# A change to a kernel

A Trainium2 kernel in raw Bass for eight cores. Each change is traced through the code before it is run; then its result is given, and at the end why.

## The inputs

From the reference program:

~~~python
kernel_name = 'mk_conv_preact_d2_conv_nhwc192_0cebe4'
~~~

The reference program's inputs, by name, type and shape, before any split over the cores:

~~~text
x: float32 [64, 56, 56, 192]
L0_conv_qkv_w: float32 [192, 576]
L0_conv_qkv_b: float32 [576]
L0_conv_proj_w: float32 [192, 192]
L0_conv_proj_b: float32 [192]
L0_conv_rel_table: float32 [169, 6]
L1_conv_w: float32 [3, 3, 1, 192]
L1_conv_b: float32 [192]
~~~

## The kernel

This version passes the check below. Parts that the changes do not touch are left out, as marked.

~~~python
import concourse.bass as bass
from concourse import mybir
from contextlib import ExitStack
CORES = 8
BATCH, HH, WW, CH = 64, 56, 56, 192
IMAGES = BATCH // CORES
WS, SHIFT, HEADS = 7, 3, 6
HD = CH // HEADS
STRIPS = HH // WS
WIN = WW // WS
L = WS * WS
TOK = WIN * L
PIX = HH * WW
ALL = IMAGES * STRIPS
MAIN = 128
TAIL = CH - MAIN
WP = 64
WN = 50
NX = 3
GROUP = CH // 32
EPS = 1e-5
LAG_STATS, LAG_NORM, LAG_SCORES, LAG_OUT, LAG_PROJ, LAG_CONV, LAG_TAIL = -11, -1, 1, 2, 3, 14, 14
UNITS = HEADS // 2
PAIRS = WIN // 2
XW = 60
MAIN_ROWS = 59
# ... lines 27 to 33 stand in the diff
SHARES = 4
RING = 4
SCALE = float(HD) ** -0.5
def swin_conv_kernel(nc, x, wqkv, vecs, bias, mask, gavg, convw, ident_d, y_main, y_tail):
# ... lines 38 to 40 left out
    with ctx:
        def sb(name, shape, dt=f32):
            return ctx.enter_context(nc.sbuf_tensor(name, shape, dt))
        def sem(name):
            return ctx.enter_context(nc.semaphore(name))
        XS = PIX
        Xm = sb("Xm", [128, NX * XS])
# ... lines 48 to 58 left out
        V = sb("V", [128, 3, PAIRS, CH])
# ... lines 60 to 63 left out
        P = sb("P", [128, 2, UNITS * WIN * 64])
# ... lines 65 to 67 left out
        ym = sb("ym", [128, 2, (MAIN_STEP + 1) * WW])
        yt = sb("yt", [128, 2, TAIL_STEP * WW])
# ... lines 70 to 72 left out
        NW = 3 * CH
# ... lines 74 to 79 left out
        zeros = sb("zeros", [128, 2 * MAIN_ROWS])
        BM = sb("BM", [128, 2, UNITS, TOK])
# ... lines 82 to 84 left out
        ident = sb("ident", [128, 128])
# ... lines 86 to 97 left out
        avg = sb("avg", [128, 2, 2, 2])
# ... lines 99 to 101 left out
        mfill = sb("mfill", [128, 2])
        ms = sb("ms", [128, 2])
        mw = sb("mw", [128, 2])
        weff = sb("weff", [128, 2, 2, 9])
        b2 = sb("b2", [128, 2, 2])
        def bank(name, n=1):
            return ctx.enter_context(nc.psum_tensor(name, [128, n, 512], f32))
        psS, psC, psO, psR = bank("psS", 3), bank("psC"), bank("psO", 2), bank("psR", 2)
# ... lines 110 to 118 left out
        w_low = sem("w_low")
        bias_parts = sem("bias_parts")
        bias_ready = sem("bias_ready")
# ... lines 122 to 129 stand in the diff
        x_stats = sem("x_stats")
        normed = sem("normed")
        high = sem("high")
# ... lines 133 to 135 left out
        qk_out = sem("qk_out")
        v_out = sem("v_out")
# ... lines 138 to 147 left out
        pt_out = sem("pt_out")
# ... lines 149 to 152 left out
        resid = sem("resid")
# ... lines 154 to 156 left out
        taken = [sem("taken1"), sem("taken2")]
        gn = [sem("gn1"), sem("gn2")]
        fixed = sem("fixed")
        conv_m = sem("conv_m")
        conv_start = sem("conv_start")
        prods = sem("prods")
        conv_p = sem("conv_p")
        stored = [sem("stored0"), sem("stored1")]
        stored_t = [sem("stored_t0"), sem("stored_t1")]
        GN, GATHER = [6, 11], [3, 4]
        FIX = 12
        def upto(per, strip, part, last=ALL - 1):
            if strip < 0:
                return 0
            if strip > last:
                strip, part = last, per
            return strip * per + part
# ... lines 174 to 179 left out
        def xtail(n, r, p0=None, p1=None):
            p = 0 if r < STRIPS // 2 else 64
            p0, p1 = (p, p + 64) if p0 is None else (p0, p1)
            return Xt[p0:p1, bass.ds((n % NX) * (XS // 2) + r % (STRIPS // 2) * TOK, TOK)]
        def grid(buf, p0, p1, base, rows, r0, nr, c0, ncol):
            v = buf[p0:p1, bass.ds(base, rows * XW)]
            return v.rearrange("p (r c) -> p r c", c=XW)[:, r0:r0 + nr, c0:c0 + ncol]
        def x1main(n, r0, nr, c0, ncol):
            return grid(x1m, 0, 128, (n % 2) * (MAIN_ROWS * XW), MAIN_ROWS, r0, nr, c0, ncol)
        def x1tail(n, p0, p1, r0, nr, c0, ncol):
            return grid(x1t, p0, p1, (n % 2) * (TAIL_ROWS * XW), TAIL_ROWS, r0, nr, c0, ncol)
        def attended(tl):
            p1, c0 = (128, 0) if tl == 0 else (64, TOK // 2)
            return psO[0:p1, :, c0:c0 + TOK // 2].rearrange("p w (a i) -> p a w i", i=L)
        def by_pair(v):
            return v.rearrange("p (a w i) -> p a w i", w=2, i=L)
        def stage(t_img, r, lag):
            k = r - lag
# ... lines 198 to 205 stand in the diff
            return min(TAIL_STEP, TAIL_ROWS - 2 - q * TAIL_STEP)
        def product(q, i):
            return prod[:, i % RING, 0:tail_rows(q) * WW]
# ... lines 209 to 232 stand in the diff
                    slot(n, r)
        vq, vk, vv, vpj, vcv = (vec[:, i:i + 2] for i in (0, 2, 4, 6, 8))
        block = ctx.enter_context(nc.Block())
        @block.sync
        def _(sp):
            half, quarter = PIX // 2, 4 * TOK
            sp.dma_start(Xm[:, 0:quarter], x[0, 0:128, 0:quarter]).then_inc(x_first[0], 16)
            for p0, c0 in ((0, 0), (64, half)):
                sp.dma_start(Xt[p0:p0 + 64, 0:half], x[0, 128:192, c0:c0 + half]).then_inc(x_first[1], 16)
            sp.dma_start(Xm[:, quarter:PIX], x[0, 0:128, quarter:PIX]).then_inc(x_first[2], 16)
            def slot(n, r):
                m = n + 2
                if r == 2 and 1 <= m < IMAGES:
                    if m == 1:
                        sp.wait_ge(consts, 16 * CONSTS)
                    else:
                        sp.wait_ge(x_loaded, 48 * (m - 1))
# ... lines 250 to 261 stand in the diff
                                 yt[:, q % 2, 0:tail_rows(q) * WW]).then_inc(stored_t[q % 2], 16)
            def load(m):
                sp.dma_start(Xm[:, bass.ds((m % NX) * XS, PIX)], x[m, 0:128, :]).then_inc(x_loaded, 16)
                half = PIX // 2
                for p0, c0 in ((0, 0), (64, half)):
# ... lines 267 to 281 stand in the diff
            def mixed(out, wc, rhs_m, rhs_t, w_first):
                terms = ((wm[:, wc], rhs_m), (wth[:, wc], rhs_t), (wtl[:, wc], rhs_t))
                for i, (w, v) in enumerate(terms):
                    a, b = (w, v) if w_first else (v, w)
                    last = mm(out, a, b, start=(i == 0), stop=(i == 2))
                return last
            def fold():
                pe.wait_ge(consts, 16 * CONSTS)
                for tl, c0 in ((0, NW), (1, NW + 128)):
                    mm(psC[:, 0, ST0 + tl:ST0 + tl + 1], wm[:, c0:c0 + 128], vv[:, 0:1], start=True, stop=False)
                    last = mm(psC[:, 0, ST0 + tl:ST0 + tl + 1], wf[0:64, c0:c0 + 128], vv[0:64, 1:2], start=False, stop=True)
                last.then_inc(folded, 1)
            pe.wait_ge(groups_loaded, 16)
            pe.wait_ge(psum_clear, 1)
            def score(r, w, hd):
                q, k = (qt, kt) if hd in (3, 4) else (qm, km)
                p = 32 * (3 if hd == 5 else hd % 3)
                p0, c0 = 64 * (hd // 3), w * L
                return mm(psS[p0:p0 + L, hd % 3, c0:c0 + L], q[p:p + 32, r % 2, c0:c0 + L],
                          k[p:p + 32, r % 2, c0:c0 + L], start=True, stop=True)
            def scores(n, r):
# ... lines 303 to 306 left out
                for w in range(WIN):
                    done = score(r, w, 2)
# ... lines 309 to 316 left out
                for w in range(2, WIN):
                    done = score(r, w, 3)
                    if w == WIN - 1:
                        done.then_inc(s_done, 1)
                    done = score(r, w, 4)
# ... lines 322 to 336 left out
            def attend(n, r, u):
# ... lines 338 to 342 left out
                for pair in range(PAIRS):
                    for top in range(2):
                        hd = u + 3 * top
                        o0, c0 = 32 * (hd % 4), (hd // 4) * (TOK // 2) + pair * L
                        for w in range(2):
                            last = mm(psO[o0:o0 + 32, w, c0:c0 + L], V[64 * w:64 * w + L, g % 3, pair, 32 * hd:32 * hd + 32],
# ... lines 349 to 366 left out
            def values(n, r, i):
                g = gidx(n, r)
                pe.wait_ge(qk_out, upto(4, g, 2 * i + 2))
                for pr in range(2):
                    p = 2 * i + pr
                    last = mixed(psR[:, place(n, r, 3 + i), pr * CH:pr * CH + CH], slice(2 * CH, 3 * CH),
                                 windows(xn[:, r % 2, :], p), windows(xts[:, r % 2, :], p), False)
                last.then_inc(v_done, 1)
            def project(n, r, tl):
                g = gidx(n, r)
# ... lines 377 to 379 left out
                c0 = NW + 128 * tl
                mixed(psO[:, tl, 0:TOK], slice(c0, c0 + 128), om[:, :], ots[:, :], True).then_inc(proj_done, 1)
            def averages(k, n, i, b):
                src = t2[:, k, :] if i else mv[:, k, :, 0]
                if i:
                    pe.wait_ge(gn[k], upto(GN[k], n, 3, IMAGES - 1))
                else:
                    pe.wait_ge(gathered[k], upto(GATHER[k], n, GATHER[k], IMAGES - 1))
                pe.wait_ge(v_out, upto(2, gidx(*b) - 1, 2))
# ... lines 389 to 398 stand in the diff
                e1, e2 = stage(n, r, LAG_PROJ + 1), stage(n, r, LAG_PROJ + 2)
                if (n, r) == (-1, STRIPS - 1):
                    fold()
# ... lines 402 to 407 left out
                if live(*s):
                    scores(*s)
                if live(*e):
                    project(*e, 0)
                    project(*e, 1)
                if live(*b):
# ... lines 414 to 423 stand in the diff
                    averages(0, a1[0], 0, b)
                if closes(*a2):
                    averages(0, a2[0], 1, b)
                if live(*b):
                    qk(*b, 2)
                if live(*o):
# ... lines 430 to 457 stand in the diff
            act.dma_start(G[:, :, :], gavg).then_inc(groups_loaded, 16)
            for dst, src in ((vec[:, :], vecs), (wm[:, :], wqkv[0:128, :]),
                             (wf[0:64, :], wqkv[128:192, :]), (wf[64:128, :], wqkv[128:192, :]),
                             (b0[0:64, :, :], bias[0:64, 0:UNITS, :]), (b0[64:128, :, :], bias[64:128, UNITS:HEADS, :]),
                             (mk[:, :, 0, :], mask[:, :, 0, :]), (mk[0:64, :, 1, :], mask[64:128, :, 1, :]),
                             (mk[64:128, :, 1, :], mask[64:128, :, 1, :]), (cw[:, :, :], convw),
                             (ident[:, :], ident_d)):
                act.dma_start(dst, src).then_inc(consts, 16)
            def split_weights():
                act.wait_ge(consts, 16 * CONSTS)
                A(wth[:, :], wf, ACT.Copy).then_inc(w_high, 1)
            def take_averages(k, n, i, b):
                if live(*b):
                    act.wait_ge(qk_done, upto(3, gidx(*b), 3))
# ... lines 472 to 478 stand in the diff
                    act.wait_ge(gn[0], upto(GN[0], n, GN[0], IMAGES - 1))
                    if n:
                        act.wait_ge(x_loaded, 48 * n)
                if tl == 0:
                    act.wait_ge(v_done, upto(2, g - 2, 2))
                    A(tok(xn[:, r % 2, :]), wt(xmain(n, r)), ACT.Identity, scale=rs[:, 0, n % 2, 0:1],
                      bias=nb1[:, n % 2, 0:1]).then_inc(normed, 1)
                    return
                act.wait_ge(low_t, upto(1, g - 2, 1))
                p0 = 0 if r < STRIPS // 2 else 64
                A(wt(nt[:, r % 2, :]), wt(xtail(n, r)), ACT.Identity, scale=rs[p0:p0 + 64, 0, n % 2, 1:2],
                  bias=nb1[p0:p0 + 64, n % 2, 1:2]).then_inc(normed, 1)
            def split(n, r):
                g = gidx(n, r)
                act.wait_ge(normed, upto(2, g, 2))
                act.wait_ge(v_done, upto(2, g - 2, 2))
                A(tok(xts[0:64, r % 2, :]), wt(nt[:, r % 2, :]), ACT.Copy).then_inc(high, 1)
            def win50(v):
                return v.rearrange("p (w t) -> p w t", t=WN)[:, :, 0:L]
            def evacuate_qk(n, r, j):
# ... lines 499 to 502 left out
                if j == 0:
                    A(wt(qm[:, r % 2, :]), win50(psR[:, place(n, r, j), 0:WIN * WN]), ACT.Identity, scale=SCALE,
                      bias=bq[:, 0:1]).then_inc(qk_out, 1)
                elif j == 1:
                    A(wt(km[:, r % 2, :]), win50(psR[:, place(n, r, j), 0:WIN * WN]), ACT.Identity, bias=vk[:, 0:1]).then_inc(qk_out, 1)
                else:
                    A(wt(qt[:, r % 2, :]), win50(psR[0:64, place(n, r, j), 0:WIN * WN]), ACT.Identity, scale=SCALE,
                      bias=bq[0:64, 1:2]).then_inc(qk_out, 1)
                    A(wt(kt[:, r % 2, :]), win50(psR[64:128, place(n, r, j), 0:WIN * WN]), ACT.Identity,
                      bias=vec[64:128, 3:4]).then_inc(qk_out, 1)
# ... lines 513 to 519 left out
            def exponentials(n, r, u):
                g = gidx(n, r)
                act.wait_ge(centred, upto(3, g, u + 1))
                dst = P[:, r % 2, u * WIN * 64:(u + 1) * WIN * 64].rearrange("p (w j) -> p w j", j=64)[:, :, 0:L]
                A(dst, sT[:, u, :].rearrange("p (w j) -> p w j", j=L), ACT.Exp).then_inc(exped, 1)
            def evacuate_pt(n, r):
# ... lines 526 to 528 left out
                src = psS[:, :, :].rearrange("p u (s i) -> p (u s) i", i=64)[:, :, 0:L]
                A(PT[:, :, :].rearrange("p u (s i) -> p (u s) i", i=L), src, ACT.Copy).then_inc(pt_out, 1)
            def evacuate_o(n, r, tl):
                g = gidx(n, r)
                if tl == 0:
                    act.wait_ge(av_done, upto(3, g, 3))
                    act.wait_ge(proj_done, upto(2, g - 1, 2))
                    A(by_pair(om[:, :]), attended(0), ACT.Copy).then_inc(o_high, 1)
                    return
                A(by_pair(ots[0:64, :]), attended(1), ACT.Copy).then_inc(o_high, 1)
            def first_tap(n, r):
                g = gidx(n, r)
                if r == 0:
                    act.wait_ge(fixed, FIX * (n + 1))
                act.wait_ge(conv_m, 8 * g)
# ... lines 544 to 558 stand in the diff
                    if 8 * g + i >= RING:
                        act.wait_ge(conv_p, 8 * g + i - RING + 1)
                    tap = TAPS[1 + i]
                    A(product(q, i).rearrange("p (a b) -> p a b", b=WW), shifted(tap),
                      ACT.Copy, scale=weff[:, n % 2, 1, tap:tap + 1]).then_inc(prods, 1)
            def slot(n, r):
                s, o, b, c = stage(n, r, LAG_SCORES), stage(n, r, LAG_OUT), (n, r), stage(n, r, LAG_TAIL)
                m, cm = stage(n, r, LAG_NORM), stage(n, r, LAG_CONV)
                a1, a2 = stage(n, r, LAG_STATS + 1), stage(n, r, LAG_STATS + 2)
                e1, e2 = stage(n, r, LAG_PROJ + 1), stage(n, r, LAG_PROJ + 2)
                if (n, r) == (-1, STRIPS - 2):
                    split_weights()
# ... lines 571 to 584 stand in the diff
                if live(*b):
                    evacuate_qk(*b, 0)
                if live(*s):
                    exponentials(*s, 0)
                if live(*o):
                    evacuate_pt(*o)
                if live(*b):
                    evacuate_qk(*b, 1)
# ... lines 593 to 598 stand in the diff
                    take_averages(1, e2[0], 1, b)
                if closes(*a1):
                    take_averages(0, a1[0], 0, b)
                if closes(*a2):
                    take_averages(0, a2[0], 1, b)
                if live(*b):
                    evacuate_qk(*b, 2)
                if tail:
                    products(*c, c[1] % 2 * 2 + 1)
                if live(*o):
                    evacuate_o(*o, 0)
                    evacuate_o(*o, 1)
# ... lines 611 to 625 stand in the diff
            for buf in (xn[:, :, :], xts[:, :, :].bitcast(f32)):
                spare = buf.rearrange("p b (w t) -> p (b w) t", t=WP)[:, :, L:WP]
                nc.gpsimd.memset(spare, 0.0)
            for b in range(2):
                nc.gpsimd.memset(x1main(b, 54, 1, 0, XW), 0.0)
                nc.gpsimd.memset(x1tail(b, 0, 128, 26, 5, 0, XW), 0.0)
# ... lines 632 to 634 left out
            def tables():
                pool.wait_ge(consts, 16 * CONSTS)
                for row in range(2):
                    for u in range(UNITS):
                        TT(BM[:, row, u, 0:TOK - L].rearrange("p (w j) -> p w j", j=L),
                           b0[:, u, :].unsqueeze(1).to_broadcast([128, WIN - 1, L]),
                           mk[:, row, 0, :].unsqueeze(1).to_broadcast([128, WIN - 1, L]), ALU.add)
                    last = TT(BM[:, row, :, TOK - L:TOK], b0[:, :, :],
                              mk[:, row, 1, :].unsqueeze(1).to_broadcast([128, UNITS, L]), ALU.add)
                last.then_inc(bias_table, 1)
                pool.wait_ge(w_low, 1)
                pool.wait_ge(folded, 1)
                for b in range(2):
                    last = nc.gpsimd.memset(P[:, b, :].rearrange("p (s j) -> p s j", j=64)[:, :, L:64], 0.0)
                last.then_inc(p_clear, 1)
            def per_window(v):
                return v.unsqueeze(2).to_broadcast([128, WIN, L])
            def centre(n, r, u):
# ... lines 653 to 655 left out
                TT(v, v, per_window(mx[:, u, :]), ALU.subtract).then_inc(centred, 1)
            def normalise(n, r, u):
                g = gidx(n, r)
                pool.wait_ge(recip, upto(1, g, 1))
                v = P[:, r % 2, u * WIN * 64:(u + 1) * WIN * 64].rearrange("p (w j) -> p w j", j=64)[:, :, 0:L]
                TT(v, v, per_window(rc[:, u, :]), ALU.mult).then_inc(probs, 1)
            def low_tail(n, r):
                g = gidx(n, r)
                if g == 1:
                    pool.wait_ge(p_clear, 1)
                pool.wait_ge(high, upto(1, g, 1))
# ... lines 667 to 673 stand in the diff
                    if i:
                        pool.wait_ge(conv_p, 8 * g + i)
                    TT(acc, acc, product(q, i), ALU.add).then_inc(conv_p, 1)
            def after(k, n, done):
                pool.wait_ge(gn[k], upto(GN[k], n, done, IMAGES - 1))
            def second_moments(k, n):
                pool.wait_ge(taken[k], upto(2, n, 1, IMAGES - 1))
                TT(dv[:, k, :], mv[:, k, :, 0], avg[:, k, 0, :], ALU.add).then_inc(gn[k], 1)
                after(k, n, 1)
                TT(t2[:, k, :], dv[:, k, :], dv[:, k, :], ALU.mult).then_inc(gn[k], 1)
                after(k, n, 2)
                TT(t2[:, k, :], t2[:, k, :], mv[:, k, :, 1], ALU.add).then_inc(gn[k], 1)
            def inverse_deviations(k, n):
                pool.wait_ge(pool_ready, 1)
                pool.wait_ge(taken[k], upto(2, n, 2, IMAGES - 1))
                if k == 0:
                    pool.wait_ge(normed, upto(2, gidx(n - 2, STRIPS - 1), 2))
                TT(gve[:, k, :], avg[:, k, 1, :], eps[:, :], ALU.add).then_inc(gn[k], 1)
                after(k, n, 4)
                TT(rs[:, k, n % 2, :], gve[:, k, :], half[:, :], ALU.pow).then_inc(gn[k], 1)
# ... lines 694 to 714 left out
            def rows(n, R, C, fill, fixes, copy):
# ... lines 716 to 728 left out
                copy(x1tail(n, 64, 128, 30, 1, 0, XW), x1tail(n, 0, 64, 1, 1, 0, XW)).then_inc(fixed, 1)
                fixes(12)
            def pads(n, part):
                copy = nc.gpsimd.tensor_copy
                def fill(dst, rows, cols, tl, p0=0):
                    z = zeros[p0:128, 0:rows * cols].rearrange("p (r c) -> p r c", c=cols)
                    v = mfill[p0:128, tl:tl + 1].unsqueeze(2).to_broadcast([128 - p0, rows, cols])
                    TT(dst, z, v, ALU.subtract).then_inc(fixed, 1)
                def fixes(done):
                    pool.wait_ge(fixed, upto(FIX, n, done, IMAGES - 1))
                R, C = MAIN_ROWS, TAIL_ROWS
                if part:
                    return rows(n, R, C, fill, fixes, copy)
                after(1, n, 11)
                pool.wait_ge(resid, upto(4, gidx(n, STRIPS - 1), 4))
                copy(x1main(n, 1, R - 2, 1, 3), x1main(n, 1, R - 2, 57, 3)).then_inc(fixed, 1)
                copy(x1tail(n, 0, 128, 1, C - 2, 1, 3), x1tail(n, 0, 128, 1, C - 2, 57, 3)).then_inc(fixed, 1)
                fixes(1)
                fill(x1main(n, 0, R, 0, XW)[:, :, 0:58:57], R, 2, 0)
# ... lines 748 to 768 stand in the diff
                    normalise(*s, 1)
                    normalise(*s, 2)
                if live(*m):
# ... lines 772 to 777 stand in the diff
                    second_moments(0, a1[0])
                if closes(*a2):
# ... lines 780 to 790 stand in the diff
            v_.memset(zeros[:, :], 0.0)
            v_.memset(psS[:, :, 0:WIN * L], 0.0).then_inc(psum_clear, 1)
            dve.wait_ge(psum_clear, 1)
            def setup():
                dve.wait_ge(pool_ready, 1)
                dve.wait_ge(w_high, 1)
                v_.tensor_tensor(wtl[:, :], wf, wth[:, :].bitcast(f32), ALU.subtract).then_inc(w_low, 1)
                v_.tensor_scalar(bq[:, :], vq, SCALE, None, ALU.mult).then_inc(bias_ready, 1)
                v_.reduce_sum(wsum[:, :], cw[:, :, :], AX.X).then_inc(bias_ready, 1)
            def setup_projection():
                dve.wait_ge(folded, 1)
                v_.tensor_tensor(bp[:, :], psC[:, 0, ST0:ST0 + 2], vpj, ALU.add).then_inc(bias_parts, 1)
                dve.wait_ge(bias_parts, 1)
                v_.tensor_tensor(bpc[:, :], bp[:, :], vcv, ALU.add).then_inc(bias_ready, 1)
# ... lines 805 to 834 left out
            def sums(n, r):
                g = gidx(n, r)
                dve.wait_ge(exped, upto(3, g, 3))
                src = P[:, r % 2, :].rearrange("p (s j) -> p s j", j=64)[:, :, 0:L]
# ... lines 839 to 876 left out
            def x1_statistics(n, r, tail):
# ... lines 878 to 880 left out
                r0 = WS * r
                pad = r == STRIPS - 1
                p0 = 0 if r < STRIPS // 2 else 64
                row = 1 + r0 - (HALF if p0 else 0)
# ... lines 885 to 906 left out
            def convolve(n, r, i):
                g = gidx(n, r)
                acc = psC[:, 0, 0:main_rows(r) * WW].rearrange("p (a b) -> p a b", b=WW)
                tap = TAPS[i]
                v = x1main(n, MAIN_STEP * r + tap // 3, main_rows(r), tap % 3, WW)
                out = acc
                if i == 1:
                    dve.wait_ge(conv_start, g + 1)
                else:
                    dve.wait_ge(conv_m, 8 * g + i - 1)
                if i == 8:
                    out = ym[:, r % 2, 0:main_rows(r) * WW].rearrange("p (a b) -> p a b", b=WW)
                    if g >= 2:
                        dve.wait_ge(stored[r % 2], 16 * (g // 2))
                v_.scalar_tensor_tensor(out=out, in0=v, scalar=weff[:, n % 2, 0, tap:tap + 1], in1=acc,
                                        op0=ALU.mult, op1=ALU.add).then_inc(conv_m, 1)
            def slot(n, r):
                s, o, e = stage(n, r, LAG_SCORES), stage(n, r, LAG_OUT), stage(n, r, LAG_PROJ)
                a, c = stage(n, r, LAG_STATS), stage(n, r, LAG_CONV)
                if (n, r) == (-1, STRIPS - 2):
# ... lines 927 to 940 stand in the diff
                    residual(*e, 1)
                if conv:
                    convolve(*c, 2)
                if live(*e):
                    x1_statistics(*e, 0)
                if conv:
                    convolve(*c, 3)
                if live(*e):
                    x1_statistics(*e, 1)
                if closes(*e):
                    norm_gather(1, e[0])
                if conv:
                    convolve(*c, 4)
# ... lines 954 to 959 left out
                if conv:
                    convolve(*c, 6)
                if live(*a) and a[0] != 1:
                    x_statistics(*a, 0)
                    x_statistics(*a, 1)
                if n == 0 and 1 <= r <= STRIPS // 2:
# ... lines 966 to 968 left out
                if conv:
                    convolve(*c, 7)
                if live(*o):
                    o_lows(*o)
                if conv:
# ... lines 974 to 985 stand in the diff
    import numpy as _np
    import concourse.bacc as _bacc
# ... lines 988 to 991 left out
    xw = _np.ascontiguousarray(xs.reshape(BATCH, STRIPS, WS, WIN, WS, CH).transpose(0, 5, 1, 3, 2, 4)
                               ).reshape(CORES, IMAGES, CH, PIX)
# ... lines 994 to 1010 left out
    bias = _np.zeros((128, HEADS, L), f)
# ... lines 1012 to 1015 left out
    for row in range(2):
# ... lines 1017 to 1027 left out
    ident = _np.eye(128, dtype=f)
# ... lines 1029 to 1039 left out
    ym = _np.concatenate([_np.asarray(core["out_0"]) for core in r.results]).reshape(BATCH, 128, 57, WW)
    yt = _np.concatenate([_np.asarray(core["out_1"]) for core in r.results]).reshape(BATCH, 2, TAIL, 29, WW)
    main = _np.concatenate([ym[:, :, 54:], ym[:, :, :53]], axis=2)
    tail = _np.concatenate([yt[:, 1, :, 26:], yt[:, 0, :, :28], yt[:, 1, :, :25]], axis=2)
    y = _np.concatenate([main, tail], axis=1).transpose(0, 2, 3, 1)
    return _np.ascontiguousarray(y)
~~~

## The check

Each version is built for the chip and then run in the instruction-level simulator with its race detector on. The run must end, and the outputs must be finite and agree with the reference within bounds. A version can fail by a data race, a semaphore race, a deadlock, NaN or inf, wrong values, a read of memory that it has not written, or a refusal by the build. The simulator fills memory that was never written with NaN and refuses most reads of bytes that still belong to an earlier tile.

## Change 1, to the kernel above

~~~diff
--- before.py
+++ after.py
@@ -27,7 +27,8 @@
 HALF = 28
 TAIL_ROWS = 31
 TAPS = (4, 0, 1, 2, 3, 5, 6, 7, 8)
-MAIN_DRAIN, TAIL_DRAIN = 6, 2
+EARLY_MAIN, EARLY_TAIL = 3, 1
+PIECES, LAST_TAIL = 4, 2
 CONSTS = 11
 MAIN_STEP, TAIL_STEP = WS, 8
 STEPS = STRIPS // 2
@@ -122,8 +123,10 @@
         folded = sem("folded")
         p_clear = sem("p_clear")
         bias_table = sem("bias_table")
-        diag_main = sem("diag_main")
-        diag_tail = sem("diag_tail")
+        diag_early = sem("diag_early")
+        diag_late = sem("diag_late")
+        edges_main = sem("edges_main")
+        edges_tail = sem("edges_tail")
         drain_conv = sem("drain_conv")
         drain_out = sem("drain_out")
         drain_stored = sem("drain_stored")
@@ -198,8 +201,10 @@
             return t_img + k // STRIPS, k % STRIPS
         def live(n, r):
             return 0 <= n < IMAGES
-        def streamed(n, r, until):
-            return live(n, r) and not (n == IMAGES - 1 and r >= until)
+        def main_streamed(n, r):
+            return 0 <= n < IMAGES - 1 and not (n == IMAGES - 2 and r >= EARLY_MAIN)
+        def tail_streamed(n, r):
+            return 0 <= n < IMAGES - 1 and not (n == IMAGES - 2 and r >= 2 * EARLY_TAIL)
         def main_rows(q):
             return MAIN_STEP + (q == STRIPS - 1)
         def tail_rows(q):
@@ -209,24 +214,36 @@
         def step(n, r):
             return n * STEPS + r // 2
         LAST_STEP = IMAGES * STEPS - 1
+        def made(n, r):
+            return step(n, r) - (STEPS - EARLY_TAIL if n == IMAGES - 1 else 0)
+        STRIPS_DONE = (IMAGES - 2) * STRIPS + EARLY_MAIN
         def closes(n, r):
             return r == STRIPS - 1 and live(n, r)
         def place(n, r, k):
             return (5 * gidx(n, r) + k) % 2
         def gidx(n, r):
             return n * STRIPS + r
-        def parts(first, end, banks):
-            return [(r, min(8, end - r), bank) for r, bank in zip(range(first, end, 8), banks)]
-        drain_main = parts(MAIN_DRAIN * MAIN_STEP, MAIN_ROWS - 2, [psS[:, 1, :], psS[:, 2, :], psR[:, 1, :]])
-        drain_tail = parts(TAIL_DRAIN * TAIL_STEP, TAIL_ROWS - 2, [psR[:, 0, :], psO[:, 0, :]])
-        drain_list = [(False, *d) for d in drain_main] + [(True, *d) for d in drain_tail]
-        diag_at, drain_at = (IMAGES - 3) % NX * XS, (IMAGES - 2) % NX * XS
-        def drain_y(k):
-            base = drain_at + sum(d[2] for d in drain_list[:k]) * WW
-            return Xm[:, base:base + drain_list[k][2] * WW]
-        def diagonal(is_tail, tap):
-            base = diag_at + (9 * is_tail + tap) * 128
+        EARLY = [(IMAGES - 2, False, MAIN_STEP * r, main_rows(r)) for r in range(EARLY_MAIN, STRIPS)]
+        EARLY += [(IMAGES - 2, True, TAIL_STEP * q, tail_rows(q)) for q in range(EARLY_TAIL, STEPS)]
+        EARLY = EARLY[:5] + [EARLY[7], EARLY[5], EARLY[6]]
+        LATE = [(IMAGES - 1, False, r0, min(8, MAIN_ROWS - 2 - r0)) for r0 in range(PIECES * MAIN_STEP, MAIN_ROWS - 2, 8)]
+        LATE += [(IMAGES - 1, True, TAIL_STEP * q, tail_rows(q)) for q in range(LAST_TAIL, STEPS)]
+        JOBS = EARLY + LATE
+        def job_bank(k):
+            return psR[:, k % 2, 0:JOBS[k][3] * WW]
+        def job_y(k):
+            img, is_tail, row, nrows = JOBS[k]
+            if img == IMAGES - 1:
+                base = (IMAGES - 1) % NX * XS + sum(j[3] for j in JOBS[len(EARLY):k]) * WW
+                return Xm[:, base:base + nrows * WW]
+            if is_tail:
+                return yt[:, row // TAIL_STEP % 2, 0:nrows * WW]
+            return ym[:, row // MAIN_STEP % 2, 0:nrows * WW]
+        def diagonal(img, is_tail, tap):
+            base = (img - 1) % NX * XS + (9 * is_tail + tap) * 128
             return Xm[:, base:base + 128]
+        def piece_bank(p):
+            return psC[:, 0, 0:MAIN_STEP * WW] if p == 0 else psS[:, p - 1, 0:MAIN_STEP * WW]
         def schedule(slot):
             for n in range(-2, IMAGES + 2):
                 for r in range(STRIPS):
@@ -250,12 +267,12 @@
                     sp.wait_ge(resid, upto(4, gidx(m - NX, STRIPS - 1), 4))
                     load(m)
                 cn, cr = stage(n, r, LAG_CONV)
-                if streamed(cn, cr, MAIN_DRAIN):
+                if main_streamed(cn, cr):
                     sp.wait_ge(conv_m, 8 * (gidx(cn, cr) + 1))
                     sp.dma_start(y_main[cn, :, cr * MAIN_STEP * WW:(cr * MAIN_STEP + main_rows(cr)) * WW],
                                  ym[:, cr % 2, 0:main_rows(cr) * WW]).then_inc(stored[cr % 2], 16)
                 cn, cr = stage(n, r, LAG_TAIL)
-                if cr % 2 and streamed(cn, cr, 2 * TAIL_DRAIN):
+                if cr % 2 and tail_streamed(cn, cr):
                     q = cr // 2
                     sp.wait_ge(conv_p, 8 * (step(cn, cr) + 1))
                     sp.dma_start(y_tail[cn, :, q * TAIL_STEP * WW:(q * TAIL_STEP + tail_rows(q)) * WW],
@@ -267,15 +284,36 @@
                     sp.dma_start(Xt[p0:p0 + 64, bass.ds((m % NX) * half, half)],
                                  x[m, 128:192, c0:c0 + half]).then_inc(x_loaded, 16)
             schedule(slot)
-            for k, (is_tail, row, rows, _) in enumerate(drain_list):
+            def store_job(k):
+                img, is_tail, row, nrows = JOBS[k]
                 sp.wait_ge(drain_out, k + 1)
-                dst = (y_tail if is_tail else y_main)[IMAGES - 1, :, row * WW:(row + rows) * WW]
-                sp.dma_start(dst, drain_y(k)).then_inc(drain_stored, 16)
+                dst = (y_tail if is_tail else y_main)[img, :, row * WW:(row + nrows) * WW]
+                if img == IMAGES - 1:
+                    done = drain_stored
+                else:
+                    done = stored_t[row // TAIL_STEP % 2] if is_tail else stored[row // MAIN_STEP % 2]
+                sp.dma_start(dst, job_y(k)).then_inc(done, 16)
+            def store_pieces(pair):
+                for p in (2 * pair, 2 * pair + 1):
+                    sp.wait_ge(conv_m, 8 * STRIPS_DONE + 16 * pair + 15 + p % 2)
+                    sp.dma_start(y_main[IMAGES - 1, :, p * MAIN_STEP * WW:(p + 1) * MAIN_STEP * WW],
+                                 ym[:, p % 2, 0:MAIN_STEP * WW]).then_inc(stored[p % 2], 16)
+            def store_step(q):
+                sp.wait_ge(conv_p, 8 * (made(IMAGES - 1, 2 * q) + 1))
+                sp.dma_start(y_tail[IMAGES - 1, :, q * TAIL_STEP * WW:(q * TAIL_STEP + tail_rows(q)) * WW],
+                             yt[:, q % 2, 0:tail_rows(q) * WW]).then_inc(stored_t[q % 2], 16)
+            for k in range(len(EARLY) + 2):
+                store_job(k)
+            store_pieces(0)
+            store_step(0)
+            for k in range(len(EARLY) + 2, len(JOBS)):
+                store_job(k)
+            store_pieces(1)
+            store_step(1)
             for b in range(2):
-                for sems, steps_done in ((stored, (IMAGES - 1) * STRIPS + MAIN_DRAIN),
-                                         (stored_t, (IMAGES - 1) * STEPS + TAIL_DRAIN)):
-                    sp.wait_ge(sems[b], 16 * len(range(b, steps_done, 2)))
-            sp.wait_ge(drain_stored, 16 * len(drain_list))
+                for sems, count in ((stored, (IMAGES - 1) * STRIPS + PIECES), (stored_t, (IMAGES - 1) * STEPS + LAST_TAIL)):
+                    sp.wait_ge(sems[b], 16 * len(range(b, count, 2)))
+            sp.wait_ge(drain_stored, 16 * len(LATE))
         @block.tensor
         def _(pe):
             mm = nc.tensor.matmul
@@ -389,10 +427,35 @@
                 pe.wait_ge(qk_out, upto(4, gidx(*b), 1))
                 for tl in range(2):
                     c0 = ST0 + 8 * k + 4 * i + tl
-                    p = psR[:, place(*b, 2), c0:c0 + 1]
+                    p = psR[:, place(*b, 2), c0:c0 + 1] if live(*b) else psO[:, 0, c0:c0 + 1]
                     mm(p, G[:, 0, 128 * tl:128 * tl + 128], src[:, 0:1], start=True, stop=False)
                     last = mm(p, G[:, 1, 128 * tl:128 * tl + 128], src[:, 1:2], start=False, stop=True)
                 last.then_inc(averaged[k], 1)
+            def convolve(k):
+                img, is_tail, row, nrows = JOBS[k]
+                if k == 0:
+                    pe.wait_ge(v_out, 2 * ALL)
+                    pe.wait_ge(qk_out, 4 * ALL)
+                    pe.wait_ge(fixed, FIX * (IMAGES - 1))
+                    pe.wait_ge(diag_early, 9)
+                if (img, is_tail) == (IMAGES - 2, True):
+                    pe.wait_ge(diag_early, 18)
+                if k == len(EARLY):
+                    pe.wait_ge(edges_main, 5)
+                if (img, is_tail) == (IMAGES - 1, True):
+                    pe.wait_ge(edges_tail, 7)
+                    pe.wait_ge(diag_late, 18)
+                if k >= 2:
+                    pe.wait_ge(drain_out, k - 1)
+                for i, tap in enumerate(TAPS):
+                    if k == len(EARLY):
+                        pe.wait_ge(diag_late, i + 1)
+                    if is_tail:
+                        v = x1tail(img, 0, 128, row + tap // 3, nrows, tap % 3, WW)
+                    else:
+                        v = x1main(img, row + tap // 3, nrows, tap % 3, WW)
+                    done = mm(job_bank(k), diagonal(img, is_tail, tap), v, start=(i == 0), stop=(i == 8))
+                done.then_inc(drain_conv, 1)
             def slot(n, r):
                 s, o, e, b = stage(n, r, LAG_SCORES), stage(n, r, LAG_OUT), stage(n, r, LAG_PROJ), (n, r)
                 a1, a2 = stage(n, r, LAG_STATS + 1), stage(n, r, LAG_STATS + 2)
@@ -414,10 +477,14 @@
                     qk(*b, 0)
                 if live(*o):
                     transpose_probs(*o)
+                if n == IMAGES and r < 3:
+                    convolve(2 * r)
                 if live(*b):
                     qk(*b, 1)
                 if closes(*e1):
                     averages(1, e1[0], 0, b)
+                if n == IMAGES and r == 3:
+                    convolve(5)
                 if closes(*e2):
                     averages(1, e2[0], 1, b)
                 if closes(*a1):
@@ -430,28 +497,14 @@
                     attend(*o, 0)
                     attend(*o, 1)
                     attend(*o, 2)
+                if n == IMAGES and r < 2:
+                    convolve(2 * r + 1)
                 if live(*b):
                     values(*b, 0)
                     values(*b, 1)
             schedule(slot)
-            last_image = IMAGES - 1
-            pe.wait_ge(fixed, FIX * IMAGES)
-            pe.wait_ge(v_out, 2 * ALL)
-            pe.wait_ge(pt_out, ALL)
-            pe.wait_ge(resid, 4 * ALL)
-            pe.wait_ge(taken[1], 2 * IMAGES)
-            for k, (is_tail, row, rows, out) in enumerate(drain_list):
-                if k == len(drain_main):
-                    pe.wait_ge(diag_tail, 9)
-                for i, tap in enumerate(TAPS):
-                    if k == 0:
-                        pe.wait_ge(diag_main, i + 1)
-                    if is_tail:
-                        v = x1tail(last_image, 0, 128, row + tap // 3, rows, tap % 3, WW)
-                    else:
-                        v = x1main(last_image, row + tap // 3, rows, tap % 3, WW)
-                    done = mm(out[:, 0:rows * WW], diagonal(is_tail, tap), v, start=(i == 0), stop=(i == 8))
-                done.then_inc(drain_conv, 1)
+            for k in range(6, len(JOBS)):
+                convolve(k)
         @block.scalar
         def _(act):
             A = nc.scalar.activation
@@ -472,7 +525,8 @@
                 act.wait_ge(averaged[k], upto(2, n, i + 1, IMAGES - 1))
                 act.wait_ge(gn[k], upto(GN[k], n - 1, GN[k], IMAGES - 1))
                 c0 = ST0 + 8 * k + 4 * i
-                A(avg[:, k, i, :], psR[:, place(*b, 2), c0:c0 + 2], ACT.Copy, scale=1.0 if i else -1.0).then_inc(taken[k], 1)
+                src = psR[:, place(*b, 2), c0:c0 + 2] if live(*b) else psO[:, 0, c0:c0 + 2]
+                A(avg[:, k, i, :], src, ACT.Copy, scale=1.0 if i else -1.0).then_inc(taken[k], 1)
             def normalise(n, r, tl):
                 g = gidx(n, r)
                 if r == 0 and tl == 0:
@@ -544,15 +598,27 @@
                 y = psC[:, 0, 0:main_rows(r) * WW].rearrange("p (a b) -> p a b", b=WW)
                 A(y, x1main(n, MAIN_STEP * r + TAPS[0] // 3, main_rows(r), TAPS[0] % 3, WW), ACT.Identity,
                   scale=weff[:, n % 2, 0, TAPS[0]:TAPS[0] + 1], bias=b2[:, n % 2, 0:1]).then_inc(conv_start, 1)
+            def first_tap_of_piece(p):
+                if p == 0:
+                    act.wait_ge(edges_main, 5)
+                    act.wait_ge(gn[1], GN[1] * IMAGES)
+                    act.wait_ge(conv_m, 8 * STRIPS_DONE)
+                    act.wait_ge(pt_out, ALL)
+                n = IMAGES - 1
+                y = piece_bank(p).rearrange("p (a b) -> p a b", b=WW)
+                A(y, x1main(n, MAIN_STEP * p + TAPS[0] // 3, MAIN_STEP, TAPS[0] % 3, WW), ACT.Identity,
+                  scale=weff[:, n % 2, 0, TAPS[0]:TAPS[0] + 1], bias=b2[:, n % 2, 0:1]).then_inc(conv_start, 1)
             def products(n, r, share):
-                q, g = r // 2, step(n, r)
+                q, g = r // 2, made(n, r)
                 def shifted(tap):
                     return x1tail(n, 0, 128, TAIL_STEP * q + tap // 3, tail_rows(q), tap % 3, WW)
-                if share == 0 and q == 0:
+                if share == 0 and q == 0 and n < IMAGES - 1:
                     act.wait_ge(fixed, FIX * (n + 1))
+                if share == 0 and q == 0 and n == IMAGES - 1:
+                    act.wait_ge(edges_tail, 7)
                 if share == 0:
                     if g >= 2:
-                        act.wait_ge(stored_t[q % 2], 16 * (g // 2))
+                        act.wait_ge(stored_t[q % 2], 16 * (step(n, r) // 2))
                     A(yt[:, q % 2, 0:tail_rows(q) * WW].rearrange("p (a b) -> p a b", b=WW), shifted(TAPS[0]),
                       ACT.Identity, scale=weff[:, n % 2, 1, TAPS[0]:TAPS[0] + 1], bias=b2[:, n % 2, 1:2]).then_inc(prods, 1)
                 for i in (2 * share, 2 * share + 1):
@@ -571,14 +637,14 @@
                 if (n, r) == (0, 0):
                     act.wait_ge(bias_ready, 3)
                     act.wait_ge(pool_ready, 1)
-                if c == (IMAGES - 1, 0):
-                    main_diagonals()
-                tail = streamed(*c, 2 * TAIL_DRAIN)
+                if n == IMAGES and r in (1, 2, 3):
+                    evict_job((1, 3, 4)[r - 1])
+                tail = tail_streamed(*c)
                 if live(*m):
                     normalise(*m, 0)
                     normalise(*m, 1)
                     split(*m)
-                if streamed(*cm, MAIN_DRAIN):
+                if main_streamed(*cm):
                     first_tap(*cm)
                 if tail:
                     products(*c, c[1] % 2 * 2 + 0)
@@ -593,6 +659,10 @@
                 if live(*s):
                     exponentials(*s, 1)
                     exponentials(*s, 2)
+                if n == IMAGES and r < 2:
+                    evict_job(2 * r)
+                if n == IMAGES and r == 4:
+                    evict_job(5)
                 if closes(*e1):
                     take_averages(1, e1[0], 0, b)
                 if closes(*e2):
@@ -611,15 +681,57 @@
                 if live(*b):
                     evacuate_v(*b, 0)
                     evacuate_v(*b, 1)
-            def main_diagonals():
-                act.wait_ge(gn[1], GN[1] * IMAGES)
-                for i, tap in enumerate(TAPS):
-                    A(diagonal(False, tap), ident[:, :], ACT.Copy, scale=weff[:, (IMAGES - 1) % 2, 0, tap:tap + 1]).then_inc(diag_main, 1)
+                if (n, r) == (IMAGES - 1, 6):
+                    diagonals(IMAGES - 2, False, 0, 4)
+                if (n, r) == (IMAGES - 1, 7):
+                    diagonals(IMAGES - 2, False, 4, 9)
+                if (n, r) == (IMAGES, 0):
+                    diagonals(IMAGES - 2, True, 0, 9)
+            def diagonals(img, is_tail, a0, a1):
+                sem_ = diag_late if img == IMAGES - 1 else diag_early
+                if a0 == 0:
+                    act.wait_ge(gn[1], GN[1] * (img + 1))
+                    act.wait_ge(resid, upto(4, gidx(img - 1, STRIPS - 1), 4))
+                for tap in TAPS[a0:a1]:
+                    A(diagonal(img, is_tail, tap), ident[:, :], ACT.Copy,
+                      scale=weff[:, img % 2, int(is_tail), tap:tap + 1]).then_inc(sem_, 1)
+            def evict_job(k):
+                img, is_tail, row, nrows = JOBS[k]
+                act.wait_ge(drain_conv, k + 1)
+                if img == IMAGES - 2 and is_tail:
+                    act.wait_ge(conv_p, 8 * (made(img, 0) + EARLY_TAIL))
+                    act.wait_ge(stored_t[row // TAIL_STEP % 2], 16 * (step(img, 2 * (row // TAIL_STEP)) // 2))
+                elif img == IMAGES - 2:
+                    act.wait_ge(conv_m, 8 * STRIPS_DONE)
+                    act.wait_ge(stored[row // MAIN_STEP % 2], 16 * (gidx(img, row // MAIN_STEP) // 2))
+                else:
+                    act.wait_ge(resid, 4 * ALL)
+                A(job_y(k), job_bank(k), ACT.Identity,
+                  bias=b2[:, img % 2, int(is_tail):int(is_tail) + 1]).then_inc(drain_out, 1)
             schedule(slot)
-            for k, (is_tail, _, rows, out) in enumerate(drain_list):
-                act.wait_ge(drain_conv, k + 1)
-                A(drain_y(k), out[:, 0:rows * WW], ACT.Identity,
-                  bias=b2[:, (IMAGES - 1) % 2, int(is_tail):int(is_tail) + 1]).then_inc(drain_out, 1)
+            last = IMAGES - 1
+            first_tap_of_piece(0)
+            first_tap_of_piece(1)
+            evict_job(6)
+            diagonals(last, False, 0, 9)
+            evict_job(7)
+            products(last, 0, 0)
+            first_tap_of_piece(2)
+            first_tap_of_piece(3)
+            products(last, 0, 1)
+            evict_job(8)
+            diagonals(last, True, 0, 9)
+            products(last, 0, 2)
+            evict_job(9)
+            products(last, 0, 3)
+            evict_job(10)
+            products(last, 2, 0)
+            evict_job(11)
+            products(last, 2, 1)
+            evict_job(12)
+            products(last, 2, 2)
+            products(last, 2, 3)
+            evict_job(13)
         @block.gpsimd
         def _(pool):
             TT = nc.gpsimd.tensor_tensor
@@ -667,7 +779,7 @@
                 TT(tok(xts[64:128, r % 2, :]), wt(nt[:, r % 2, :]), tok(xts[0:64, r % 2, :].bitcast(f32)), ALU.subtract).then_inc(low_t, 1)
                 pool.wait_ge(low_t, upto(1, g, 1))
             def add_products(n, r, share):
-                q, g = r // 2, step(n, r)
+                q, g = r // 2, made(n, r)
                 acc = yt[:, q % 2, 0:tail_rows(q) * WW]
                 for i in (2 * share, 2 * share + 1):
                     pool.wait_ge(prods, 9 * g + i + 2)
@@ -748,21 +860,41 @@
                 fixes(2)
                 fill(x1tail(n, 0, 128, 0, C, 0, XW)[:, :, 0:58:57], C, 2, 1)
                 fixes(4)
+            def tail_columns():
+                n = IMAGES - 1
+                pool.wait_ge(resid, 4 * ALL)
+                nc.gpsimd.tensor_copy(x1tail(n, 0, 128, 1, TAIL_ROWS - 2, 1, 3),
+                                      x1tail(n, 0, 128, 1, TAIL_ROWS - 2, 57, 3)).then_inc(edges_tail, 1)
+            def tail_edges():
+                n, copy = IMAGES - 1, nc.gpsimd.tensor_copy
+                def fill(dst, p0, rows, cols):
+                    z = zeros[p0:128, 0:rows * cols].rearrange("p (r c) -> p r c", c=cols)
+                    v = mfill[p0:128, 1:2].unsqueeze(2).to_broadcast([128 - p0, rows, cols])
+                    TT(dst, z, v, ALU.subtract).then_inc(edges_tail, 1)
+                pool.wait_ge(edges_tail, 1)
+                fill(x1tail(n, 0, 128, 0, TAIL_ROWS, 0, XW)[:, :, 0:58:57], 0, TAIL_ROWS, 2)
+                pool.wait_ge(edges_tail, 2)
+                fill(x1tail(n, 64, 128, 26, 1, 0, XW), 64, 1, XW)
+                pool.wait_ge(edges_tail, 3)
+                copy(x1tail(n, 0, 64, 0, 1, 0, XW), x1tail(n, 64, 128, 29, 1, 0, XW)).then_inc(edges_tail, 1)
+                copy(x1tail(n, 0, 64, 29, 1, 0, XW), x1tail(n, 64, 128, 1, 1, 0, XW)).then_inc(edges_tail, 1)
+                copy(x1tail(n, 64, 128, 0, 1, 0, XW), x1tail(n, 0, 64, 28, 1, 0, XW)).then_inc(edges_tail, 1)
+                copy(x1tail(n, 64, 128, 30, 1, 0, XW), x1tail(n, 0, 64, 1, 1, 0, XW)).then_inc(edges_tail, 1)
             def slot(n, r):
                 s, m, c = stage(n, r, LAG_SCORES), stage(n, r, LAG_NORM), stage(n, r, LAG_TAIL)
                 a1, a2 = stage(n, r, LAG_STATS + 1), stage(n, r, LAG_STATS + 2)
                 e1, e2, e3 = (stage(n, r, LAG_PROJ + k) for k in (1, 2, 3))
                 c1 = stage(n, r, LAG_TAIL + 1)
-                tail = streamed(*c, 2 * TAIL_DRAIN)
+                tail = tail_streamed(*c)
                 if live(*s):
                     centre(*s, 0)
                     centre(*s, 1)
                     centre(*s, 2)
-                if streamed(*c1, 2 * TAIL_DRAIN):
+                if tail_streamed(*c1):
                     add_products(*c1, c1[1] % 2 * 2 + 1)
                 if tail:
                     add_products(*c, c[1] % 2 * 2 + 0)
-                if closes(*e3):
+                if closes(*e3) and e3[0] < IMAGES - 1:
                     pads(e3[0], 0)
                 if live(*s):
                     normalise(*s, 0)
@@ -772,6 +904,8 @@
                     if live(*s):
                         pool.wait_ge(probs, upto(3, gidx(*s), 3))
                     low_tail(*m)
+                if e1 == (IMAGES - 1, STRIPS - 1):
+                    tail_columns()
                 if closes(*e1):
                     second_moments(1, e1[0])
                 if closes(*a1):
@@ -780,11 +914,15 @@
                     input_norm(a2[0])
                 if closes(*e2):
                     conv_weights(e2[0])
-                if closes(*e3):
+                if closes(*e3) and e3[0] < IMAGES - 1:
                     pads(e3[0], 1)
                 if (n, r) == (-1, STRIPS - 1):
                     tables()
             schedule(slot)
+            tail_edges()
+            for q in range(LAST_TAIL):
+                for share in range(SHARES):
+                    add_products(IMAGES - 1, 2 * q, share)
         @block.vector
         def _(dve):
             v_ = nc.vector
@@ -927,14 +1065,12 @@
                     setup()
                 if (n, r) == (-1, STRIPS - 1):
                     setup_projection()
-                conv = streamed(*c, MAIN_DRAIN)
+                conv = main_streamed(*c)
                 if live(*s):
                     add_bias(*s)
                     maxima(*s)
                 if live(*e):
                     residual(*e, 0)
-                if c == (IMAGES - 1, 0):
-                    tail_diagonals()
                 if conv:
                     convolve(*c, 1)
                 if live(*e):
@@ -974,12 +1110,44 @@
                     convolve(*c, 8)
                 if closes(*a):
                     norm_gather(0, a[0])
-            def tail_diagonals():
-                dve.wait_ge(gn[1], GN[1] * IMAGES)
-                for tap in range(9):
-                    v_.tensor_scalar(diagonal(True, tap), ident[:, :], weff[:, (IMAGES - 1) % 2, 1, tap:tap + 1], None,
-                                     ALU.mult).then_inc(diag_tail, 1)
+            def main_edges():
+                n, copy = IMAGES - 1, v_.tensor_copy
+                def fill(dst, rows, cols):
+                    z = zeros[:, 0:rows * cols].rearrange("p (r c) -> p r c", c=cols)
+                    v = mfill[:, 0:1].unsqueeze(2).to_broadcast([128, rows, cols])
+                    v_.tensor_tensor(dst, z, v, ALU.subtract).then_inc(edges_main, 1)
+                dve.wait_ge(resid, 4 * ALL)
+                copy(x1main(n, 1, MAIN_ROWS - 2, 1, 3), x1main(n, 1, MAIN_ROWS - 2, 57, 3)).then_inc(edges_main, 1)
+                dve.wait_ge(gn[1], GN[1] * (IMAGES - 1) + 6)
+                dve.wait_ge(edges_main, 1)
+                fill(x1main(n, 0, MAIN_ROWS, 0, XW)[:, :, 0:58:57], MAIN_ROWS, 2)
+                dve.wait_ge(edges_main, 2)
+                fill(x1main(n, 54, 1, 0, XW), 1, XW)
+                dve.wait_ge(edges_main, 3)
+                copy(x1main(n, 0, 1, 0, XW), x1main(n, MAIN_ROWS - 2, 1, 0, XW)).then_inc(edges_main, 1)
+                copy(x1main(n, MAIN_ROWS - 1, 1, 0, XW), x1main(n, 1, 1, 0, XW)).then_inc(edges_main, 1)
+            def convolve_pair(pair):
+                n, base = IMAGES - 1, 8 * STRIPS_DONE + 16 * pair
+                for i in range(1, 9):
+                    for p in (2 * pair, 2 * pair + 1):
+                        k = 2 * (i - 1) + p % 2
+                        acc = piece_bank(p).rearrange("p (a b) -> p a b", b=WW)
+                        out = acc
+                        if i == 1:
+                            dve.wait_ge(conv_start, STRIPS_DONE + p + 1)
+                        else:
+                            dve.wait_ge(conv_m, base + k - 1)
+                        if i == 8:
+                            out = ym[:, p % 2, 0:MAIN_STEP * WW].rearrange("p (a b) -> p a b", b=WW)
+                            dve.wait_ge(stored[p % 2], 16 * ((gidx(n, 0) + p) // 2))
+                        tap = TAPS[i]
+                        v_.scalar_tensor_tensor(out=out, in0=x1main(n, MAIN_STEP * p + tap // 3, MAIN_STEP, tap % 3, WW),
+                                                scalar=weff[:, n % 2, 0, tap:tap + 1], in1=acc,
+                                                op0=ALU.mult, op1=ALU.add).then_inc(conv_m, 1)
             schedule(slot)
+            main_edges()
+            for pair in range(PIECES // 2):
+                convolve_pair(pair)
 _SHAPES = [(IMAGES, 128, MAIN_ROWS * WW - 2 * WW), (IMAGES, 128, (TAIL_ROWS - 2) * WW)]
 def kernel(x, L0_conv_qkv_w, L0_conv_qkv_b, L0_conv_proj_w, L0_conv_proj_b, L0_conv_rel_table,
            L1_conv_w, L1_conv_b):
~~~

### Trace

1. Hunks in the diff's order.
- Constants: the DRAIN constants go; `EARLY_MAIN, EARLY_TAIL = 3, 1`, `PIECES, LAST_TAIL = 4, 2` arrive.
- Semaphores: `diag_main`/`diag_tail` become `diag_early`, `diag_late`, `edges_main`, `edges_tail`.
- Helpers: `main_streamed`, `tail_streamed`, `made`, `STRIPS_DONE`, `JOBS`, `job_bank` (psR, 2 banks), `job_y` (ym, yt or Xm), `diagonal` (Xm), `piece_bank` (psC, psS).
- SP: streamed stores are limited; `store_job`, `store_pieces`, `store_step` follow the schedule.
- PE: `averages` moves to psO when `b` is not live; `convolve(k)` runs inside slots of n = 8 and after them.
- ACT: `take_averages` reads the same place; `first_tap_of_piece`, new waits in `products`, `diagonals`, `evict_job` in slots and a closing sequence.
- Pool: `add_products` uses `made`; `tail_columns`, `tail_edges`; `pads` stops at image 6.
- DVE: `main_edges`, `convolve_pair`; the tail diagonals go.

2. Job list. IMAGES = 8, STRIPS = 8, STEPS = 4. The first EARLY line gives image 6 main strips r = 3..7 (indices 0..4). The second gives image 6 tail q = 1, 2, 3 (indices 5, 6, 7), rows 8, 16, 24. Then `EARLY[:5] + [EARLY[7], EARLY[5], EARLY[6]]` makes job 5 = q 3, job 6 = q 1, job 7 = q 2. LATE: main rows 28, 36, 44, 52 with 8, 8, 8, 5 rows (jobs 8..11), tail q = 2 and 3 with 8 and 5 rows (jobs 12, 13). Fourteen jobs; coverage of image 7 main is 28 piece rows plus 29, which is 57.

3. Widths: 8 rows × 56 = 448 fp32, within a 512-column bank. Late job outputs in Xm take (29 + 13) × 56 = 2352 columns, under 3136. Diagonals take 18 × 128 = 2304 columns. All fit.

4. Diagonal location: image 6 uses slot 5 % 3 = 2, last held by image 5. `diagonals` waits `resid` for image 5's last strip, 4 × 47 + 4 = 192. SP loads no image after 7, and 7 % 3 = 1, so nothing refills slot 2. Image 7's diagonals go to slot 0, image 6's, whose `resid` is waited for too. That closes.

5. Which strips stream last? Stage at (8,0) with lag 14: k = -14, giving (6,2). `main_streamed(6,2)` is true and (6,3) is false, so conv_m reaches 8 × 51 = 408, equal to `8 * STRIPS_DONE`. Tail: (6,0) and (6,1) stream at (7,6) and (7,7), so q = 0 of image 6, step 24, is the last streamed tail step.

6. PE against ACT pairing: PE issues convolve 0, 1 at (8,0), 2, 3 at (8,1), 4 at (8,2), 5 at (8,3). ACT evicts 0 at (8,0), 1 and 2 at (8,1), 3 at (8,2), 4 at (8,3), 5 at (8,4). `if k >= 2: pe.wait_ge(drain_out, k - 1)` frees bank k % 2 from job k-2. Convolve 3 waits for drain_out 2, given at the start of ACT's (8,1). The two-bank rotation holds.

7. Main waits in `evict_job`. Job 0 has row 21, r = 3, buffer ym[1]. It waits `stored[1]` for 16 × (51 // 2) = 400. Odd strips among 0..50 number 25, so 400 is reachable. Job 1 (r = 4) waits `stored[0]` for 16 × 26 = 416; even strips among 0..50 number 26. Job 2 (r = 5) waits for 16 × (53 // 2) = 416 on `stored[1]`; job 0's store is the 26th. Job 3 (54 // 2 = 27) needs job 1's store; job 4 (55 // 2 = 27) needs job 2's. All counts match the issue order.

8. Does job 0's wait `conv_m >= 408` hold back work it needs? On ACT it stands before `evacuate_o(7,6)` in slot (8,0). On DVE, `o_lows(*o)` with o = (7,6) stands before `convolve(*c, 8)` of (6,2), which gives the 408th increment. If `o_lows` waits for `o_high` of its own strip, that is a cycle. The body of `o_lows` is left out, so this stays open and is not relied on.

9. Tail waits in `evict_job`. Job 5 is q = 3, row 24. The line `act.wait_ge(stored_t[row // TAIL_STEP % 2], 16 * (step(img, 2 * (row // TAIL_STEP)) // 2))` gives stored_t[3 % 2] = stored_t[1] and step(6, 6) = 24 + 3 = 27, 27 // 2 = 13, so the value is 208. Who has incremented stored_t[1] by then? The streamed SP stores cover steps 0..24; the odd ones are 1, 3, ..., 23, twelve of them, which is 192.

10. Where is the thirteenth? Step 25 is q = 1 of image 6, which is job 6. SP stores it in `store_job(6)`, after `store_job(5)` in `for k in range(len(EARLY) + 2)`, and each waits `drain_out, k + 1`. `store_job(5)` wants drain_out 6, which only `evict_job(5)` gives. Job 5's own store also increments stored_t[1], but it follows the eviction. The remaining incrementer, `store_step(1)`, is last on SP. ACT issues `evict_job(5)` in slot (8,4) and `evict_job(6)` after the schedule, behind it on the same queue.

11. The closed cycle: ACT in job 5 waits for stored_t[1] ≥ 208; SP, at `store_job(5)`, waits for drain_out ≥ 6; drain_out stays at 5. The other tail wait of job 5, `conv_p` ≥ 8 × (24 + 1) = 200, is satisfied. PE then stops too: convolve 7 wants drain_out 6. No increment from DVE or Pool touches these two semaphores. The order of the job list is fixed in Python, so no timing escapes it.

12. For comparison, jobs 6 and 7 would wait for 16 × (25 // 2) = 192 on stored_t[1] and 16 × (26 // 2) = 208 on stored_t[0]. Even steps 0..24 number 13, so both are reachable. Only the q = 3 job, placed ahead of q = 1 in the same yt buffer, has an unreachable count.

13. Remaining places. `made(7, 0)` = 28 - 3 = 25, so Pool and ACT product counts continue from 25 steps made. `convolve_pair(0)` ends at conv_m 408 + 16, matching `store_pieces`' 423 and 424 thresholds. `edges_main` reaches 5 and `edges_tail` reaches 7: one copy, two fills, four copies. No earlier failure shows there.

14. Weighing: the stall at job 5 is certain on every schedule and rests wholly on printed lines. The possible cycle at job 0 would be met earlier but is of the same kind. The forecast is that the run stops with ACT, SP and PE waiting on each other.

Verdict before the run: it deadlocks (chance of passing: 2 in 100).

### Result

The version deadlocked.

~~~text
DeadlockException: Deadlock detected!
simulate(): machine quiescent with 10 timeline(s) still parked — deadlock:
  Core 0: DVE waits for ACT, ACT waits for DVE.
  Core 0: DVE is stuck at I-18467 (TensorTensor, kernel.py:986): o_high (Sem143) is 124 and must be >= 126. ACT I-13561 (Activation, kernel.py:590) would add 1, but comes 3 instructions after I-13557, where ACT is stuck; 3 more instructions would add to it.
  Core 0: ACT is stuck at I-13557 (EventSemaphore, just before kernel.py:709): conv_m (Sem157) is 407 and must be >= 408. DVE I-18470 (TensorScalarPtr, kernel.py:1059) would add 1, but comes 2 instructions after I-18467, where DVE is stuck; 32 more instructions would add to it.
  Core 0: PL is stuck at I-15786 (TensorCopy, kernel.py:866): resid (Sem146) is 248 and must be >= 256. DVE I-18474 (TensorTensor, kernel.py:1009) would add 2, but comes 5 instructions after I-18467, where DVE is stuck; 5 more instructions would add to it.
  Core 0: PE is stuck at I-10497 (EventSemaphore, just before kernel.py:324): o_high (Sem143) is 124 and must be >= 126. ACT I-13561 (Activation, kernel.py:590) would add 1, but comes 3 instructions after I-13557, where ACT is stuck; 3 more instru
~~~

## Trying a fix

Step 8 named this cycle and left it open: DVE lacks `o_high` 126, due from `evacuate_o(7,6)`; ACT lacks `conv_m` 408, holding 407, in `evict_job(0)`. That eviction must follow `evacuate_o`. Steps 9 to 11 name a second deadlock, still hidden, which needs q = 1 before q = 3.

~~~diff
--- before.py
+++ after.py
@@ -226,5 +226,4 @@
         EARLY = [(IMAGES - 2, False, MAIN_STEP * r, main_rows(r)) for r in range(EARLY_MAIN, STRIPS)]
         EARLY += [(IMAGES - 2, True, TAIL_STEP * q, tail_rows(q)) for q in range(EARLY_TAIL, STEPS)]
-        EARLY = EARLY[:5] + [EARLY[7], EARLY[5], EARLY[6]]
         LATE = [(IMAGES - 1, False, r0, min(8, MAIN_ROWS - 2 - r0)) for r0 in range(PIECES * MAIN_STEP, MAIN_ROWS - 2, 8)]
         LATE += [(IMAGES - 1, True, TAIL_STEP * q, tail_rows(q)) for q in range(LAST_TAIL, STEPS)]
@@ -660,6 +659,4 @@
                     exponentials(*s, 1)
                     exponentials(*s, 2)
-                if n == IMAGES and r < 2:
-                    evict_job(2 * r)
                 if n == IMAGES and r == 4:
                     evict_job(5)
@@ -682,4 +679,6 @@
                     evacuate_v(*b, 0)
                     evacuate_v(*b, 1)
+                if n == IMAGES and r < 2:
+                    evict_job(2 * r)
                 if (n, r) == (IMAGES - 1, 6):
                     diagonals(IMAGES - 2, False, 0, 4)
~~~

ACT now gives `o_high` 126 before it waits for `conv_m` 408, and PE asks for `drain_out` 1 only in slot (8,1). Tail jobs 5, 6, 7 then wait for 192, 208, 208 on their own semaphores; job 5's store supplies the last. The closing counts of 224 also have their stores. The remaining risk is a race in the new closing code, such as `mfill` in `tail_edges`, whose writer is left out. Chance of passing: 80 in 100.

The patched version passed the check.

The run confirms that both queue orders now complete, though not on a chip. It tested neither the move nor the new job order alone, so the job order rests on the count. The 224 of the try is what `products` waits for on each `stored_t` in ACT's closing sequence; SP's last waits on those semaphores are for 240. The fault is cured. Jobs 0 and 2 are evicted later in their slots, though only job 0 needed the move. "That eviction must follow `evacuate_o`" holds only while `evict_job` keeps its `conv_m` wait: the `stored[1]` wait of 400 already guards `ym[:, 1]`.

## Why change 1 failed

An in-order queue may wait only for work that needs nothing issued behind that wait. The rule comes from the two instruction streams. Before the change, ACT's evictions stood after the schedule, with every `evacuate_o` ahead of them, and the `conv_m` wait that ACT had inside the slots, in `first_tap`, was only for the previous strip's count.

A chip would hang as well: the code fixes both queue orders, and the Trainium skill's page on debugging hangs names an unsatisfiable set of semaphore waits as a kernel-level cause.

The trace in hindsight. The forecast of a deadlock was right, but the trace rested on another one. Steps 9 to 11 find job 5's unreachable `stored_t[1]` count, real by the code but not run; the patched version puts q = 1 first. Step 8's doubt is what the result settles: `o_lows` does wait for its own strip's `o_high`. Its body is not printed, so step 8 could only ask.

Step 7, "All counts match the issue order", holds for `stored` but leaves out the `conv_m` wait that step 8 takes up. Step 14, "the stall at job 5 is certain on every schedule", is false: ACT stops at job 0, so job 5 is never reached. Step 14 also forecasts ACT, SP and PE waiting on each other, while the message names ACT and DVE as the two in the cycle.

To carry over. When an in-order queue gains a wait, list what that queue issues behind it, in the same slot and after it, and check whether the awaited work needs any of it first, directly or through another queue. When jobs sharing a double buffer are reordered, recount each buffer-free wait against the stores issued before it.
